# A change to a kernel

A Trainium2 kernel in raw Bass. Each change is traced through the code before it is run; then its result is given, and at the end why.

## The inputs

From the reference program:

~~~python
kernel_name = 'mk_sandwich_d1_jaxref_r8_9dc564'
~~~

The reference program's inputs, by name, type and shape:

~~~text
L0_attn_x: float32 [8, 256, 128]
L0_attn_W_qkv: float32 [128, 384]
L0_attn_b_qkv: float32 [384]
L0_attn_W_out: float32 [128, 128]
L0_attn_b_out: float32 [128]
L0_attn_rel_bias: float32 [257, 16]
L0_ffn_w1_w: float32 [512, 128]
L0_ffn_w1_s: float32 [512]
L0_ffn_w2_w: float32 [512, 128]
L0_ffn_w2_s: float32 [512]
L0_ffn_h1_w: float32 [512, 512]
L0_ffn_h1_s: float32 [512]
L0_ffn_h2_w: float32 [512, 512]
L0_ffn_h2_s: float32 [512]
L0_ffn_w3_w: float32 [128, 512]
L0_ffn_w3_s: float32 [128]
~~~

## The kernel

This version passes the check below. Parts that the changes do not touch are left out, as marked.

~~~python
import concourse.bass as bass
from concourse import mybir
from contextlib import ExitStack
F32 = mybir.dt.float32
F32R = mybir.dt.float32r
I32 = mybir.dt.int32
AX = mybir.AxisListType
ALU = mybir.AluOpType
ACT = mybir.ActivationFunctionType
B, S, D = 8, 256, 128
H, DK = 16, 8
HID = 512
P = 128
EPS = 1e-5
TOK = B * S
NT = TOK // P
TPB = S // P
MAX_REL = 128
REL = 2 * MAX_REL + 1
WIN = P + S
EXT = WIN + P - 1
CH = 512
NCH = TOK // CH
TPC = CH // P
BPC = CH // S
NK = HID // P
PAIRS = H // 2
GROUPS = H // 4
HALF = H // 2
PARTS = 4
KROWS = PARTS * DK
VC = DK + 1
PRING = 4
RANGES = 2
RPAIRS = PAIRS // RANGES
# ... lines 36 to 43 left out
def windows(ap, start, step, count, width):
    return bass.AP(tensor=ap.tensor, offset=ap.offset + start, ap=[list(ap.ap[0]), [step, count], [1, width]])
def pair_windows(ap, s):
    return bass.AP(tensor=ap.tensor, offset=ap.offset + 2 * s * WIN,
                   ap=[list(ap.ap[0]), [WIN, 2], [P, 2], [1, S]])
def reverse(ap):
    n = ap.shape[-1]
    return bass.AP(tensor=ap.tensor, offset=ap.offset + n - 1, ap=[list(ap.ap[0]), [-1, n]])
def reverse_rows(ap):
    (row, m), (_, n) = ap.ap[1], ap.ap[2]
    return bass.AP(tensor=ap.tensor, offset=ap.offset + n - 1, ap=[list(ap.ap[0]), [row, m], [-1, n]])
def build(nc, x, wq, wk, wv, bq, bk, bv, wo, bo, ext, w1, s1, w2, s2, h1, h1s, h2, h2s, w3, w3s,
          ident_in, out):
    ctx = ExitStack()
    with ctx:
        def sb(name, shape, dt=F32):
            return ctx.enter_context(nc.sbuf_tensor(name, shape, dt))
        def sem(name):
            return ctx.enter_context(nc.semaphore(name))
        ident = sb("ident", [P, P])
        identr = sb("identr", [P, P], F32R)
        wq_sb = sb("wq_sb", [P, D])
        wk_sb = sb("wk_sb", [P, D])
        wv_sb = sb("wv_sb", [P, D])
        wo_sb = sb("wo_sb", [P, D])
        bq_sb = sb("bq_sb", [P, 2])
        bv_bc = sb("bv_bc", [P, D])
        bo_bc = sb("bo_bc", [P, D])
# ... lines 72 to 78 left out
        xT = sb("xT", [P, CH])
# ... lines 80 to 84 left out
        qk_hi = [parts[:, 0, :, :] for parts in qk_parts]
        qk_lo = [parts[:, 1, :, :] for parts in qk_parts]
        raw = sb("raw", [P, H, WIN])
# ... lines 88 to 92 left out
        q_rows = room[:, rows_at:rows_at + 2 * PAIRS * S].rearrange("p (a h n) -> p a h n", a=2, h=PAIRS)
        k_rows = room[:, rows_at + 2 * PAIRS * S:rows_at + 4 * PAIRS * S].rearrange(
            "p (a h n) -> p a h n", a=2, h=PAIRS)
        g_parts = room[:, 0:2 * NK * CH * GSLOTS].rearrange("p (a q k n) -> p a q k n", a=2, q=GSLOTS, k=NK)
        a1_parts = room[:, 2 * NK * CH * GSLOTS:2 * NK * CH * (GSLOTS + 1)].rearrange(
            "p (a k n) -> p a k n", a=2, k=NK)
# ... lines 99 to 108 stand in the diff
        onT = sb("onT", [P, S])
        y_and_z = sb("y_and_z", [P, 2 * TPB * D])
        y = y_and_z[:, 0:TPB * D].rearrange("p (t d) -> p t d", t=TPB)
        z = y_and_z[:, TPB * D:2 * TPB * D].rearrange("p (t d) -> p t d", t=TPB)
        w_low_max = sb("w_low_max", [P, WCOLS // WPIECE])
# ... lines 114 to 118 left out
        gate = raw[:, :, :].rearrange("p h c -> p (h c)")[:, 0:2 * CH].rearrange("p (a n) -> p a n", a=2)
        y3T = y_and_z[:, 0:CH]
        x_norm = (xn, y_and_z[:, :].rearrange("p (t d) -> p t d", t=TPC))
        place = [ctx.enter_context(nc.psum_tensor(f"place{i}", [P, 2, 2 * S], F32)) for i in range(3)]
        pv = ctx.enter_context(nc.psum_tensor("pv", [P, 512], F32))
# ... lines 124 to 150 stand in the diff
        var_set = sem("var_set")
        rstd_set = sem("rstd_set")
        xn_set = sem("xn_set")
        xnT_ready = sem("xnT_ready")
        xT_set = sem("xT_set")
# ... lines 156 to 162 stand in the diff
        parts_out = [sem(f"parts_out{c}") for c in range(NCH)]
        rows_in = [[sem(f"rows_in{r}{p}") for p in range(2)] for r in range(RANGES)]
        mrow_in = [sem(f"mrow_in{r}") for r in range(RANGES)]
        ms_ready = sem("ms_ready")
        ms_read = sem("ms_read")
        mT_ready = sem("mT_ready")
        mrow_set = sem("mrow_set")
# ... lines 170 to 216 left out
        block = ctx.enter_context(nc.Block())
        def layer_parts(c, i, k):
# ... lines 219 to 227 stand in the diff
            return sum(piece * WPIECE >= at for at in (W2, W_H1, W_H2, W3))
        WPIECES = WCOLS // WPIECE
# ... lines 230 to 232 left out
        GPLACE = (0, 1, 1, 0)
        def biases_by(pairs, b, s):
# ... lines 235 to 242 stand in the diff
            if i + SHARED < B * PAIRS:
                eng.wait_ge(ms_read, i + SHARED + 1)
            else:
                eng.wait_ge(exp_done, i - 2)
# ... lines 247 to 302 stand in the diff
            matrices = ((W1, w1), (W2, w2), (W_H1, h1), (W_H2, h2), (W3, w3))
            for b in range(B):
                if b > 0:
                    load_mrow(b, 1)
                if 1 <= b <= len(matrices):
                    at, src = matrices[b - 1]
                    sp.dma_start(w_lo[:, at:at + src.shape[-1]], src).then_inc(ffn_w_in[b - 1], 16)
                if b + 2 < B:
                    sp.wait_ge(st_ready, b * PAIRS + RPAIRS)
# ... lines 312 to 314 left out
                if b + 2 < B:
                    sp.wait_ge(st_ready, b * PAIRS + PAIRS)
                    load_rows(b + 2, 1)
            ov = out.rearrange("(t p) d -> p t d", p=P)
            for c in range(NCH):
                sp.wait_ge(out_set, c + 1)
                sp.dma_start(ov[:, c * TPC:(c + 1) * TPC, :], xs[:, c * TPC:(c + 1) * TPC, :]).then_inc(out_done, 16)
# ... lines 322 to 346 stand in the diff
                                        table_hi[:, 2 * s:2 * s + 2, :].bitcast(F32),
                                        ALU.subtract).then_inc(table_lo_set, 1)
            for b in range(B - 2):
                inv_std(b * 2 + NCH + 1, TPB)
                inv_std(b * 2 + NCH + 2, TPB)
            def weights_low(piece):
                cols = slice(piece * WPIECE, (piece + 1) * WPIECE)
                pool.wait_ge(w_hi_set, piece + 1)
                nc.gpsimd.tensor_tensor(w_lo[:, cols], w_lo[:, cols], w_hi[:, cols].bitcast(F32),
                                        ALU.subtract).then_inc(w_lo_set, 1)
            def gate_low(c):
                for k in range(0, NK, 2):
                    pool.wait_ge(g_hi_act, c * (NK // 2) + k // 2 + 1)
                    hi, lo = layer_parts(c, 1, k)
                    nc.gpsimd.tensor_tensor(lo, act_f[:, GPLACE[c], k, :], hi.bitcast(F32),
                                            ALU.subtract).then_inc(g_lo_pool, 1)
# ... lines 363 to 369 left out
            inv_std((B - 1) * 2 + NCH + 1, TPB)
            inv_std((B - 1) * 2 + NCH + 2, TPB)
            gate_low(3)
            for c in range(NCH):
# ... lines 374 to 380 stand in the diff
                last.then_inc(dve_order, 1)
                dve.wait_ge(dve_order, base + 1)
# ... lines 383 to 387 left out
                nc.vector.tensor_scalar(var, var, EPS, None, ALU.add).then_inc(var_set, 1)
# ... lines 389 to 391 left out
            def x_moments(c):
                dve.wait_ge(x_in[c], 16)
                moments(lambda t: xs[:, c * TPC + t, :], TPC, c * 2, c * TPC)
            def x_normalize(c):
                dve.wait_ge(rstd_set, c + 1)
                if c >= 2:
                    dve.wait_ge(xnT_ready, c - 1)
# ... lines 399 to 428 stand in the diff
                    mx[:, s // RPAIRS, :, :, s % RPAIRS].rearrange("p i k -> p k i"),
                    tile_of(b * PAIRS + s)[:, :, :].rearrange("p k (i n) -> p k i n", i=TPB),
                    AX.X, ALU.max, negate=True).then_inc(ms_read, 1)
            def write_bias(i):
                wait_score_place(dve, i)
                nc.vector.tensor_copy(tile_of(i)[:, :, :].rearrange("p k (j n) -> p k j n", j=2),
                                      pair_windows(raw[:, :, :], i % PAIRS)).then_inc(bias_set_dve, 1)
            base = POST_MOMENTS
            def weigh(b, it):
                dve.wait_ge(o_ready, b * TPB + it + 1)
                heads = misc[:, :].rearrange("p (h c) -> p h c", h=H)
                n = b * 6 + base + 1 + it
                nc.vector.reciprocal(rsum[:, :], heads[:, :, DK]).then_inc(dve_order, 1)
                dve.wait_ge(dve_order, n)
                nc.vector.tensor_tensor(
                    on[:, it, :].rearrange("p (h d) -> p h d", h=H), heads[:, :, 0:DK],
                    rsum[:, :].rearrange("p (h o) -> p h o", o=1).broadcast_to((P, H, DK)),
                    ALU.mult).then_inc(on_set, 1)
            def attn_moments(b):
                dve.wait_ge(y_ready, b + 1)
                nc.vector.tensor_tensor(y[:, :, :], misc[:, 0:TPB * D].rearrange("p (t d) -> p t d", t=TPB),
                                        bo_bc[:, :].rearrange("p (o d) -> p o d", o=1).broadcast_to((P, TPB, D)),
                                        ALU.add).then_inc(y_read, 1)
                dve.wait_ge(y_read, b + 1)
                moments(lambda t: y[:, t, :], TPB, b * 6 + base + 2)
            def residual(b):
                dve.wait_ge(rstd_set, b * 2 + NCH + 1)
# ... lines 456 to 470 left out
            def z_low(b):
                dve.wait_ge(z_hi_set, b + 1)
                tok = slice(b * S, (b + 1) * S)
                nc.vector.tensor_tensor(z_parts[:, 1, tok], misc[:, 0:S], z_parts[:, 0, tok].bitcast(F32),
                                        ALU.subtract).then_inc(z_lo_set, 1)
            def weights_low(piece):
# ... lines 477 to 479 left out
                else:
                    dve.wait_ge(w_hi_set, piece + 1)
                    nc.vector.tensor_tensor(w_lo[:, cols], w_lo[:, cols], w_hi[:, cols].bitcast(F32),
                                            ALU.subtract).then_inc(w_lo_dve, 1)
                    dve.wait_ge(w_lo_dve, piece - POOL_PIECES + 1)
                nc.vector.tensor_reduce(w_low_max[:, piece:piece + 1], w_lo[:, cols], AX.X, ALU.max,
# ... lines 486 to 491 stand in the diff
                    if b + 1 < B:
                        maxima(b + 1, s)
# ... lines 494 to 496 left out
                    if s + 2 in BY_DVE:
# ... lines 498 to 503 stand in the diff
                        if s == 4:
# ... lines 505 to 514 left out
            nc.vector.tensor_reduce(w_low_any[:, :], bank[0][0:1, 0:P], AX.X, ALU.max).then_inc(w_low_any_set, 1)
            base3 = base + 6 * B
            def layer_low(c, i, tiles=range(NK)):
                for k in tiles:
                    dve.wait_ge((a1_hi_set, a2_hi_set)[i], c * NK + (k + 1))
                    hi, lo = layer_parts(c, i, k)
                    nc.vector.tensor_tensor(lo, act_f[:, i, k, :], hi.bitcast(F32),
                                            ALU.subtract).then_inc((a1_lo_set, a2_lo_set)[i], 1)
# ... lines 523 to 559 left out
            def last_norm(c):
                dve.wait_ge(y3_set, c + 1)
                moments(lambda t: xn[:, t, :], TPC, c * 2 + base3)
                dve.wait_ge(rstd_set, c + (NCH + 2 * B + 1))
# ... lines 564 to 568 left out
                nc.vector.tensor_tensor(xc, xc, xn[:, :, :], ALU.add).then_inc(out_set, 1)
            last_norm(0)
            for c in range(2, NCH):
                layer_low(c, 0)
                layer_low(c, 1)
                last_norm(c - 1)
# ... lines 575 to 617 stand in the diff
                    act.wait_ge(mrow_in[r], b * MROW_DMAS * 16)
                nc.scalar.copy(mrow[:, r, :], misc[0:2 * RPAIRS, 0:S]).then_inc(mrow_set, 1)
            minus_max(0, 0)
            def probabilities(b, s):
                act.wait_ge(st_ready, b * PAIRS + (s + 1))
                if not (b == 0 and s < PRING):
                    act.wait_ge(pv_ready, b * GROUPS + ((s - PRING) // 2 + 1))
                nc.scalar.activation(probs[:, s % PRING, :, :, :].rearrange("p k j n -> p (k j n)"),
                                     tile_of(b * PAIRS + s)[:, :, :].rearrange("p k n -> p (k n)"),
                                     ACT.Exp).then_inc(exp_done, 1)
            def write_bias(i):
                wait_score_place(act, i)
                nc.scalar.copy(tile_of(i)[:, :, :].rearrange("p k (j n) -> p k j n", j=2),
                               pair_windows(raw[:, :, :], i % PAIRS)).then_inc(bias_set, 1)
            def keep_weighted(b, g):
                act.wait_ge(pv_ready, b * GROUPS + (g + 1))
                nc.scalar.copy(oT[:, b % 2, g, :], reverse(pv[:, 0:S])).then_inc(oT_set, 1)
            def keep_onT(b):
                act.wait_ge(onT_ready, b + 1)
                nc.scalar.copy(onT[:, :], misc[:, 0:S]).then_inc(onT_set, 1)
            def keep_zT(b):
                act.wait_ge(zT_ready, b + 1)
                nc.scalar.copy(z_parts[:, 0, b * S:(b + 1) * S], misc[:, 0:S]).then_inc(z_hi_set, 1)
            def weights_high(piece):
# ... lines 642 to 648 stand in the diff
                    ahead = b * PAIRS + s + 1
                    if ahead < B * PAIRS and ahead % PAIRS in BY_ACT:
                        write_bias(ahead)
                    probabilities(b, s)
                    if s == 0:
# ... lines 654 to 659 stand in the diff
                        minus_max(b + 1, 0)
                    if s >= 2 and s % 2 == 0:
                        keep_weighted(b, s // 2 - 1)
                    if s == 7 and b > 0 and b + 1 < B:
                        if b == 1:
                            for c in range(NCH):
                                act.wait_ge(parts_out[c], PARTS_OUT)
# ... lines 667 to 673 left out
            def gates(c):
                def high(k):
                    act.wait_ge(gate_set, c * NK + (k + 1))
                    nc.scalar.copy(layer_parts(c, 1, k)[0], act_f[:, GPLACE[c], k, :]).then_inc(g_hi_act, 1)
                for k in range(NK):
# ... lines 679 to 681 left out
                    nc.scalar.activation(gate[:, k % 2, :], bank[GBANK[k % 2][0]], ACT.Silu,
                                         scale=hs[:, 0, k:k + 1]).then_inc(silu_done, 1)
# ... lines 684 to 688 left out
            def layer(c, i, first=False):
                ready, done, hi_set, lo_set = ((a1_ready, a1_set, a1_hi_set, a1_lo_set),
                                               (a2_ready, a2_set, a2_hi_set, a2_lo_set))[i]
                for k in range(NK):
# ... lines 693 to 695 left out
                    nc.scalar.activation(act_f[:, i, k, :], bank[HBANK[i][k]], ACT.Gelu,
                                         scale=hs[:, 2 + i, k:k + 1]).then_inc(done, 1)
# ... lines 698 to 727 left out
            keep_y3T(NCH - 1)
            keep_y3(NCH - 1)
# ... lines 730 to 766 stand in the diff
                        mm(tile_of(b * PAIRS + s)[:, half, it * S:(it + 1) * S],
                           rows(q_rows, b, half, s)[:, it * P:(it + 1) * P], rows(k_rows, b, half, s),
                           start=(it == 0), stop=False, skip_group_check=True)
            def max_bias(b, s):
                if b == 0 and s % 2 == 0:
                    pe.wait_ge(table_hi_set, s // 2 + 1)
                for half in range(2):
                    last = mm(tile_of(b * PAIRS + s)[:, half, :], identr[:, :],
                              windows(table_hi[:, 2 * s + half, :], 0, P, 2, S),
                              start=False, stop=True, skip_group_check=True)
                last.then_inc(ms_ready, 1)
            def maxima_T(b, r):
                pe.wait_ge(ms_read, b * PAIRS + RPAIRS * (r + 1))
                for it in range(TPB):
                    last = nc.tensor.transpose(misc[0:2 * RPAIRS, it * P:(it + 1) * P],
                                               mx[:, r, it, :, :].rearrange("p k s -> p (k s)"), ident[:, :])
                last.then_inc(mT_ready, 1)
            def scores(b, s):
                if s % RPAIRS == 0:
                    pe.wait_ge(mrow_in[s // RPAIRS], (b + 1) * MROW_DMAS * 16)
                tile = tile_of(b * PAIRS + s)
                if s in BY_PE:
                    wait_score_place(pe, b * PAIRS + s)
                elif s in BY_DVE:
                    pe.wait_ge(bias_set_dve, biases_by(BY_DVE, b, s))
                else:
                    pe.wait_ge(bias_set, biases_by(BY_ACT, b, s))
                for j in range(2):
                    for half in range(2):
                        last = mm(tile[:, half, j * S:(j + 1) * S],
                                  rows(k_rows, b, half, s)[:, j * P:(j + 1) * P], rows(q_rows, b, half, s),
                                  start=(s in BY_PE and j == 0), stop=False, skip_group_check=True)
                if s not in BY_PE:
                    last.then_inc(st_ready, 1)
            def score_bias(b, s):
                if b == 0:
                    pe.wait_ge(table_lo_set, BY_PE.index(s) + 1)
                for half in range(2):
                    for part in (table_hi[:, 2 * s + half, :], table_lo[:, LOW_AT_SLOT[2 * s + half], :]):
                        last = mm(tile_of(b * PAIRS + s)[:, half, :], identr[:, :], windows(part, 0, P, 2, S),
                                  start=False, stop=True, skip_group_check=True)
                last.then_inc(st_ready, 1)
            def weighted(b, g):
                pe.wait_ge(exp_done, b * PAIRS + (2 * g + 2))
                if b * GROUPS + g > 0:
                    pe.wait_ge(oT_set, b * GROUPS + g)
# ... lines 813 to 817 left out
            def back(b, it):
                if it == 0:
                    pe.wait_ge(oT_set, b * GROUPS + GROUPS)
                else:
                    pe.wait_ge(on_set, b * TPB + it)
# ... lines 823 to 826 left out
            def heads_T(b):
                pe.wait_ge(on_set, b * TPB + TPB)
# ... lines 829 to 831 left out
            def project(b):
                pe.wait_ge(onT_set, b + 1)
                for it in range(TPB):
                    last = mm(misc[:, it * P:(it + 1) * P], onT[:, it * P:(it + 1) * P], wo_sb[:, :],
                              start=True, stop=True)
                last.then_inc(y_ready, 1)
            def norm_T(b):
                pe.wait_ge(z_set, b + 1)
# ... lines 840 to 860 stand in the diff
                        max_scores(b + 1, s)
# ... lines 862 to 864 left out
                    if s == 0:
# ... lines 866 to 869 left out
                        if b == 0:
                            pe.wait_ge(mrow_set, 1)
# ... lines 872 to 875 left out
                    if b > 0:
                        if s == 1:
                            pe.wait_ge(mrow_set, b * RANGES + 2)
# ... lines 879 to 881 left out
                        if s == 3:
# ... lines 883 to 891 stand in the diff
                    if s == 7 and b > 0 and more:
                        pe.wait_ge(mrow_set, b * RANGES + 3)
# ... lines 894 to 898 left out
            pe.wait_ge(exp_done, B * PAIRS)
            mm(bank[0][0:1, 0:P], w_low_top[:, :], ident[:, :], start=True, stop=True).then_inc(w_low_row, 1)
# ... lines 901 to 909 left out
            def columns(at, j, k, width):
# ... lines 911 to 993 left out
def kernel(**inputs):
# ... lines 995 to 1006 left out
    weights = lambda m: m.T.reshape(NK, P, -1).transpose(1, 0, 2).reshape(P, -1)
# ... lines 1008 to 1026 left out
~~~

## The check

Each version is built for the chip and then run in the instruction-level simulator with its race detector on. The run must end, and the outputs must be finite and agree with the reference within bounds. A version can fail by a data race, a semaphore race, a deadlock, NaN or inf, wrong values, a read of memory that it has not written, or a refusal by the build. The simulator fills memory that was never written with NaN and refuses most reads of bytes that still belong to an earlier tile.

## Change 1, to the kernel above

~~~diff
--- before.py
+++ after.py
@@ -99,10 +99,12 @@
         vx = sb("vx", [P, NT, H, VC])
         mx = sb("mx", [P, RANGES, TPB, 2, RPAIRS])
         mrow = sb("mrow", [2 * RPAIRS, RANGES, S], F32R)
-        zeros = sb("zeros", [RPAIRS, S], F32R)
+        zeros = sb("zeros", [2 * PAIRS, S], F32R)
+        ones = sb("ones", [2 * PAIRS, S], F32R)
+        blank = sb("blank", [P, P], F32R)
         ring = sb("ring", [P, PRING * 4 * S])
         probs = ring[:, :].rearrange("p (a k j n) -> p a k j n", a=PRING, k=2, j=2)
-        qk_f = ring[:, 0:4 * CH].rearrange("p (a i n) -> p a i n", a=2, i=2)
+        xT_of = (ring[:, 0:CH], xT[:, :], ring[:, 0:CH], xT[:, :])
         oT = sb("oT", [P, 2, GROUPS, S])
         rsum = sb("rsum", [P, H])
         on = sb("on", [P, TPB, D])
@@ -124,27 +126,29 @@
         misc = ctx.enter_context(nc.psum_tensor("misc", [P, 512], F32))
         bank = [place[0][:, 0, :], place[0][:, 1, :], place[1][:, 0, :], place[1][:, 1, :],
                 place[2][:, 0, :], place[2][:, 1, :], pv[:, :], misc[:, :]]
-        TBANK, QBANK, KBANK = (0, 4), (1, 5), (2, 7)
+        TBANK, QBANK, KBANK, VBANK = (0, 4, 0, 7), (1, 5, 1, 7), (2, 7, 7, 7), (3, 6, 6, 7)
+        LATE = NCH - 1
         GBANK = ((0, 1), (2, 3))
         HBANK = ((4, 5, 6, 4), (5, 6, 4, 5))
         def tile_of(i):
-            return place[(i + 1) % 3]
+            return place[1 + i % 2 if i < PAIRS else (i + 1) % 3]
         SHARED = PAIRS - 2
-        q_dram = nc.dram_tensor("q_parts", (2, P, TOK), F32, kind="Internal").ap()
-        k_dram = nc.dram_tensor("k_parts", (3, P, TOK), F32, kind="Internal").ap()
+        q_dram = nc.dram_tensor("q_parts", (PARTS, P, TOK), F32, kind="Internal").ap()
+        k_dram = nc.dram_tensor("k_parts", (PARTS, P, TOK), F32, kind="Internal").ap()
         x_in = [sem(f"x_in{c}") for c in range(NCH)]
         ident_loaded = sem("ident_loaded")
         qkv_w_in = sem("qkv_w_in")
+        bv_in = sem("bv_in")
         out_w_in = sem("out_w_in")
         raw_in = [sem(f"raw_in{i}") for i in range(GROUPS)]
         scales_in = sem("scales_in")
         ffn_w_in = [sem(f"ffn_w_in{i}") for i in range(5)]
         const_set = sem("const_set")
-        psum_zeroed = sem("psum_zeroed")
+        blank_set = sem("blank_set")
         bq_scaled = sem("bq_scaled")
         identr_set = sem("identr_set")
         ones_set = sem("ones_set")
-        zeros_set = sem("zeros_set")
+        extra_in = sem("extra_in")
         table_hi_set = sem("table_hi_set")
         table_lo_set = sem("table_lo_set")
         dve_order = sem("dve_order")
@@ -156,7 +160,6 @@
         q_ready = sem("q_ready")
         k_ready = sem("k_ready")
         v_ready = sem("v_ready")
-        qk_f_set = sem("qk_f_set")
         qk_hi_set = sem("qk_hi_set")
         qk_lo_set = sem("qk_lo_set")
         v_set = sem("v_set")
@@ -219,9 +222,10 @@
             if i == 0:
                 return a1_parts[:, 0, k, :], a1_parts[:, 1, k, :]
             return g_parts[:, 0, c % GSLOTS, k, :], g_parts[:, 1, c % GSLOTS, k, :]
-        ROW_DMAS = 2 * PARTS + 2
+        ROW_DMAS = 4
+        ZERO_DMAS = 2
         MROW_DMAS = 2
-        PARTS_OUT = 5 * 16
+        PARTS_OUT = 8 * 16
         POST_MOMENTS = 2 * NCH
         scale = float(1.0 / DK ** 0.5)
         def matrix_of(piece):
@@ -235,8 +239,8 @@
             return b * len(pairs) + sum(i <= s for i in pairs)
         BY_ACT = tuple(s for s in range(PAIRS) if s not in BY_PE + BY_DVE)
         def wait_max_place(eng, i):
-            if 3 <= i <= PAIRS:
-                eng.wait_ge(ms_read, i - 2)
+            if 2 <= i < PAIRS:
+                eng.wait_ge(ms_read, i - 1)
             elif i > PAIRS:
                 eng.wait_ge(exp_done, i - PAIRS)
         def wait_score_place(eng, i):
@@ -247,56 +251,63 @@
         @block.sync
         def _(sp):
             xv = x.rearrange("(t p) d -> p t d", p=P)
-            for c, (dst, src) in enumerate(((ident, ident_in), (wq_sb, wq), (wk_sb, wk), (wv_sb, wv))):
+            for c in range(NCH):
                 sp.dma_start(xs[:, c * TPC:(c + 1) * TPC, :], xv[:, c * TPC:(c + 1) * TPC, :]).then_inc(x_in[c], 16)
-                sp.dma_start(dst[:, :], src).then_inc(ident_loaded if c == 0 else qkv_w_in, 16)
+                if c == 0:
+                    sp.dma_start(ident[:, :], ident_in).then_inc(ident_loaded, 16)
+            for g in range(GROUPS):
+                sp.dma_start(raw[:, 4 * g:4 * g + 4, :],
+                             bass.AP(tensor=ext.tensor, offset=4 * g * EXT,
+                                     ap=[[1, P], [EXT, 4], [1, WIN]])).then_inc(raw_in[g], 16)
+            sp.wait_ge(ones_set, 2)
+            for half in range(2):
+                to = 64 * half + KROWS
+                sp.dma_start(q_rows[to:to + 1, :, :, :].bitcast(F32), zeros[:, :].bitcast(F32)).then_inc(extra_in, 16)
+                sp.dma_start(k_rows[to:to + 1, :, :, :].bitcast(F32), ones[:, :].bitcast(F32)).then_inc(extra_in, 16)
             def store_parts(c):
                 tok = slice(c * CH, (c + 1) * CH)
-                sp.wait_ge(qk_hi_set, c * 2 + 2)
-                sp.dma_start(q_dram[0, :, tok], qk_hi[c][:, 0, :].bitcast(F32)).then_inc(parts_out[c], 16)
-                for plane in (0, 2):
-                    sp.dma_start(k_dram[plane, :, tok], qk_hi[c][:, 1, :].bitcast(F32)).then_inc(parts_out[c], 16)
-                sp.wait_ge(qk_lo_set, c * 2 + 2)
-                sp.dma_start(q_dram[1, :, tok], qk_lo[c][:, 0, :].bitcast(F32)).then_inc(parts_out[c], 16)
-                sp.dma_start(k_dram[1, :, tok], qk_lo[c][:, 1, :].bitcast(F32)).then_inc(parts_out[c], 16)
+                for i, (dram, hi_planes, lo_planes) in enumerate(((q_dram, (0, 2), (1, 3)), (k_dram, (0, 3), (1, 2)))):
+                    sp.wait_ge(qk_hi_set, c * 2 + i + 1)
+                    for plane in hi_planes:
+                        sp.dma_start(dram[plane, :, tok], qk_hi[c][:, i, :].bitcast(F32)).then_inc(parts_out[c], 16)
+                    sp.wait_ge(qk_lo_set, c * 2 + i + 1)
+                    for plane in lo_planes:
+                        sp.dma_start(dram[plane, :, tok], qk_lo[c][:, i, :].bitcast(F32)).then_inc(parts_out[c], 16)
             def zero_rows(b, r):
                 for half in range(2):
                     to = 64 * half + KROWS
                     sp.dma_start(q_rows[to:to + 1, b % 2, r * RPAIRS:(r + 1) * RPAIRS, :].bitcast(F32),
-                                 zeros[:, :].bitcast(F32)).then_inc(rows_in[r][b % 2], 16)
+                                 zeros[0:RPAIRS, :].bitcast(F32)).then_inc(rows_in[r][b % 2], 16)
             def load_rows(b, r):
                 if b % BPC == 0 and r == 0:
                     sp.wait_ge(parts_out[b // BPC], PARTS_OUT)
                 if b >= 2:
                     zero_rows(b, r)
                 for half in range(2):
-                    for c in range(0, PARTS, 2):
-                        to = 64 * half + DK * c
-                        for rows, dram, part in ((q_rows, q_dram, 0), (k_rows, k_dram, c // 2)):
-                            src = bass.AP(tensor=dram.tensor,
-                                          offset=(part * P + half * HALF + r * RPAIRS) * TOK + b * S,
-                                          ap=[[H * TOK, 2 * DK], [TOK, RPAIRS], [1, S]])
-                            sp.dma_start(rows[to:to + 2 * DK, b % 2, r * RPAIRS:(r + 1) * RPAIRS, :].bitcast(F32),
-                                         src).then_inc(rows_in[r][b % 2], 16)
+                    to = 64 * half
+                    for rows, dram in ((q_rows, q_dram), (k_rows, k_dram)):
+                        src = bass.AP(tensor=dram.tensor, offset=(half * HALF + r * RPAIRS) * TOK + b * S,
+                                      ap=[[H * TOK, KROWS], [TOK, RPAIRS], [1, S]])
+                        sp.dma_start(rows[to:to + KROWS, b % 2, r * RPAIRS:(r + 1) * RPAIRS, :].bitcast(F32),
+                                     src).then_inc(rows_in[r][b % 2], 16)
             def load_mrow(b, r):
                 sp.wait_ge(mrow_set, b * RANGES + r + 1)
                 for half in range(2):
                     to = 64 * half + KROWS
                     sp.dma_start(q_rows[to:to + 1, b % 2, r * RPAIRS:(r + 1) * RPAIRS, :].bitcast(F32),
                                  mrow[half * RPAIRS:(half + 1) * RPAIRS, r, :].bitcast(F32)).then_inc(mrow_in[r], 16)
-            sp.wait_ge(zeros_set, 1)
-            for b in range(2):
-                for r in range(RANGES):
-                    zero_rows(b, r)
             store_parts(0)
             for r in range(RANGES):
                 load_rows(0, r)
-            for c in range(1, NCH):
-                store_parts(c)
             load_rows(1, 0)
+            store_parts(1)
             load_mrow(0, 0)
             load_rows(1, 1)
+            store_parts(2)
             load_mrow(0, 1)
+            for dst, src in ((wo_sb[:, :], wo), (bo_bc[:, :], bo.broadcast_to((P, D)))):
+                sp.dma_start(dst, src).then_inc(out_w_in, 16)
+            store_parts(LATE)
             for dst, src in ((hs[:, 0, :], s1), (hs[:, 1, :], s2), (hs[:, 2, :], h1s), (hs[:, 3, :], h2s),
                              (w3s_sb[:, :], w3s)):
                 sp.dma_start(dst, src).then_inc(scales_in, 16)
@@ -322,25 +333,17 @@
             sp.wait_ge(out_done, NCH * 16)
         @block.gpsimd
         def _(pool):
-            def ones_rows(parity):
-                for half in range(2):
-                    r = 64 * half + KROWS
-                    nc.gpsimd.memset(k_rows[r:r + 1, parity, :, :].bitcast(F32), 1.0).then_inc(ones_set, 1)
-                    pool.wait_ge(ones_set, 2 * parity + half + 1)
             nc.gpsimd.memset(mhalf[:, :], -0.5).then_inc(const_set, 1)
-            nc.gpsimd.memset(zeros[:, :].bitcast(F32), 0.0).then_inc(zeros_set, 1)
-            pool.wait_ge(const_set, 1)
-            ones_rows(0)
+            nc.gpsimd.memset(zeros[:, :].bitcast(F32), 0.0).then_inc(ones_set, 1)
+            nc.gpsimd.memset(ones[:, :].bitcast(F32), 1.0).then_inc(ones_set, 1)
+            nc.gpsimd.memset(vx[:, :, :, DK:VC], 1.0).then_inc(const_set, 1)
+            pool.wait_ge(const_set, 2)
             def inv_std(n, width, at=0):
                 pool.wait_ge(var_set, n)
                 nc.gpsimd.tensor_tensor(rstd[:, at:at + width], mv[:, at:at + width, 1], mhalf[:, 0:width],
                                         ALU.pow).then_inc(rstd_set, 1)
             for c in range(NCH):
                 inv_std(c + 1, TPC, c * TPC)
-                if c == 0:
-                    nc.gpsimd.memset(vx[:, :, :, DK:VC], 1.0).then_inc(const_set, 1)
-            pool.wait_ge(qk_lo_set, 2 * NCH)
-            ones_rows(1)
             for i, s in enumerate(BY_PE):
                 pool.wait_ge(table_hi_set, s // 2 + 1)
                 nc.gpsimd.tensor_tensor(table_lo[:, 2 * i:2 * i + 2, :], raw[:, 2 * s:2 * s + 2, :],
@@ -374,7 +377,7 @@
                 inv_std(c + NCH + 2 * B + 1, TPC)
         @block.vector
         def _(dve):
-            nc.vector.memset(pv[:, :], 0.0).then_inc(psum_zeroed, 1)
+            nc.vector.memset(blank[:, :].bitcast(F32), 0.0).then_inc(blank_set, 1)
             def moments(src, tiles, base, at=0):
                 for t in range(tiles):
                     last = nc.vector.bn_stats(stats[:, t, :], src(t))
@@ -399,30 +402,45 @@
                 for t in range(TPC):
                     last = normalize(x_norm[c % 2][:, t, :], xs[:, c * TPC + t, :], t, c * TPC)
                 last.then_inc(xn_set, 1)
+            def q_and_k_low(c, i):
+                dve.wait_ge(qk_hi_set, c * 2 + (i + 1))
+                src = bank[(QBANK, KBANK)[i][c]].rearrange("p (b n) -> p b n", b=BPC)
+                nc.vector.scalar_tensor_tensor(
+                    out=qk_lo[c][:, i, :].rearrange("p (b n) -> p b n", b=BPC),
+                    in0=reverse_rows(src) if i == 0 else src, scalar=bq_sb[:, i:i + 1],
+                    in1=qk_hi[c][:, i, :].bitcast(F32).rearrange("p (b n) -> p b n", b=BPC),
+                    op0=ALU.add, op1=ALU.subtract).then_inc(qk_lo_set, 1)
+            def keep_v(c):
+                dve.wait_ge(v_ready, c + 1)
+                if c == 0:
+                    dve.wait_ge(const_set, 2)
+                    dve.wait_ge(bv_in, 16)
+                nc.vector.tensor_tensor(
+                    vx[:, c * TPC:(c + 1) * TPC, :, 0:DK],
+                    bank[VBANK[c]].rearrange("p (t h d) -> p t h d", t=TPC, h=H),
+                    bv_bc[:, :].rearrange("p (o h d) -> p o h d", o=1, h=H).broadcast_to((P, TPC, H, DK)),
+                    ALU.add).then_inc(v_set, 1)
             x_moments(0)
             x_normalize(0)
+            dve.wait_ge(qkv_w_in, 80)
+            nc.vector.tensor_scalar(wq_sb[:, :], wq_sb[:, :], scale, None, ALU.mult).then_inc(bq_scaled, 1)
+            nc.vector.tensor_scalar(bq_sb[:, 0:1], bq_sb[:, 0:1], scale, None, ALU.mult).then_inc(bq_scaled, 1)
             x_moments(1)
-            x_normalize(1)
-            x_moments(2)
-            dve.wait_ge(qkv_w_in, 96)
-            nc.vector.tensor_scalar(bq_sb[:, 0:1], bq_sb[:, 0:1], scale, None, ALU.mult).then_inc(bq_scaled, 1)
-            x_moments(3)
             dve.wait_ge(ident_loaded, 16)
             nc.vector.tensor_copy(identr[:, :], ident[:, :]).then_inc(identr_set, 1)
-            for c in range(NCH):
-                if c + 2 < NCH:
-                    x_normalize(c + 2)
-                dve.wait_ge(v_ready, c + 1)
-                dve.wait_ge(const_set, 2)
-                nc.vector.tensor_tensor(
-                    vx[:, c * TPC:(c + 1) * TPC, :, 0:DK],
-                    bank[3].rearrange("p (t h d) -> p t h d", t=TPC, h=H),
-                    bv_bc[:, :].rearrange("p (o h d) -> p o h d", o=1, h=H).broadcast_to((P, TPC, H, DK)),
-                    ALU.add).then_inc(v_set, 1)
-                for i in range(2):
-                    dve.wait_ge(qk_hi_set, c * 2 + (i + 1))
-                    nc.vector.tensor_tensor(qk_lo[c][:, i, :], qk_f[:, c % 2, i, :],
-                                            qk_hi[c][:, i, :].bitcast(F32), ALU.subtract).then_inc(qk_lo_set, 1)
+            x_normalize(1)
+            q_and_k_low(0, 0)
+            q_and_k_low(0, 1)
+            x_moments(2)
+            keep_v(0)
+            x_normalize(2)
+            q_and_k_low(1, 0)
+            q_and_k_low(1, 1)
+            keep_v(1)
+            x_moments(3)
+            q_and_k_low(2, 0)
+            q_and_k_low(2, 1)
+            keep_v(2)
             def maxima(b, s):
                 dve.wait_ge(ms_ready, b * PAIRS + s + 1)
                 nc.vector.tensor_reduce(
@@ -486,6 +504,7 @@
                                         apply_absolute_value=True).then_inc(w_low_max_set, 1)
             for s in range(PAIRS):
                 maxima(0, s)
+            x_normalize(LATE)
             dve.wait_ge(out_w_in, 32)
             for b in range(B):
                 for s in range(PAIRS):
@@ -498,6 +517,11 @@
                         if b == 0:
                             dve.wait_ge(raw_in[(s + 2) // 2], 16)
                         write_bias(b * PAIRS + s + 2)
+                    if b == 0:
+                        if s in (2, 3):
+                            q_and_k_low(LATE, s - 2)
+                        if s == 4:
+                            keep_v(LATE)
                     if b > 0:
                         if s in (1, 2):
                             weigh(b - 1, s - 1)
@@ -575,43 +599,33 @@
             last_norm(NCH - 1)
         @block.scalar
         def _(act):
-            for dst, src in ((bq_sb[:, 0:1], bq), (bq_sb[:, 1:2], bk), (bv_bc, bv.broadcast_to((P, D)))):
+            for dst, src in ((wq_sb, wq), (wk_sb, wk), (wv_sb, wv), (bq_sb[:, 0:1], bq), (bq_sb[:, 1:2], bk)):
                 act.dma_start(dst[:, :], src).then_inc(qkv_w_in, 16)
-            for dst, src in ((wo_sb, wo), (bo_bc, bo.broadcast_to((P, D)))):
-                act.dma_start(dst[:, :], src).then_inc(out_w_in, 16)
+            act.dma_start(bv_bc[:, :], bv.broadcast_to((P, D))).then_inc(bv_in, 16)
             act.wait_ge(const_set, 1)
             nc.scalar.activation(table_loaded[:, :], mhalf[:, 0:1], ACT.Exp)
-            act.wait_ge(x_in[1], 16)
-            for g in range(GROUPS):
-                act.dma_start(raw[:, 4 * g:4 * g + 4, :],
-                              bass.AP(tensor=ext.tensor, offset=4 * g * EXT,
-                                      ap=[[1, P], [EXT, 4], [1, WIN]])).then_inc(raw_in[g], 16)
-            act.wait_ge(qkv_w_in, 96)
             def keep_xT(c):
                 act.wait_ge(xnT_ready, c + 1)
-                if c > 0:
-                    act.wait_ge(v_ready, c)
-                nc.scalar.copy(xT[:, :], bank[TBANK[c % 2]]).then_inc(xT_set, 1)
+                if c >= 2:
+                    act.wait_ge(v_ready, c - 1)
+                nc.scalar.copy(xT_of[c], bank[TBANK[c]]).then_inc(xT_set, 1)
+            def q_and_k_high(c, i):
+                act.wait_ge((q_ready, k_ready)[i], c + 1)
+                src = bank[(QBANK, KBANK)[i][c]].rearrange("p (b n) -> p b n", b=BPC)
+                nc.scalar.activation(qk_hi[c][:, i, :].rearrange("p (b n) -> p b n", b=BPC),
+                                     reverse_rows(src) if i == 0 else src, ACT.Identity,
+                                     bias=bq_sb[:, i:i + 1]).then_inc(qk_hi_set, 1)
             def table_high(g):
                 act.wait_ge(raw_in[g], 16)
                 nc.scalar.copy(table_hi[:, 4 * g:4 * g + 4, :], raw[:, 4 * g:4 * g + 4, :]).then_inc(table_hi_set, 1)
-            keep_xT(0)
-            act.wait_ge(bq_scaled, 1)
-            for c in range(NCH):
-                if c >= 2:
-                    act.wait_ge(qk_lo_set, (c - 1) * 2)
-                for i, (ready, banks) in enumerate(((q_ready, QBANK), (k_ready, KBANK))):
-                    act.wait_ge(ready, c + 1)
-                    src = bank[banks[c % 2]].rearrange("p (b n) -> p b n", b=BPC)
-                    nc.scalar.activation(qk_f[:, c % 2, i, :].rearrange("p (b n) -> p b n", b=BPC),
-                                         reverse_rows(src) if i == 0 else src, ACT.Identity,
-                                         bias=bq_sb[:, i:i + 1], scale=scale if i == 0 else 1.0).then_inc(qk_f_set, 1)
-                if c + 1 < NCH:
-                    keep_xT(c + 1)
+            for c in range(LATE):
+                keep_xT(c)
+                if c == 0:
+                    act.wait_ge(bq_scaled, 2)
                 for i in range(2):
-                    act.wait_ge(qk_f_set, c * 2 + (i + 1))
-                    nc.scalar.copy(qk_hi[c][:, i, :], qk_f[:, c % 2, i, :]).then_inc(qk_hi_set, 1)
+                    q_and_k_high(c, i)
                 table_high(c)
+            table_high(GROUPS - 1)
             def minus_max(b, r):
                 act.wait_ge(mT_ready, b * RANGES + r + 1)
                 if b > 0:
@@ -642,7 +656,7 @@
                 act.wait_ge(ffn_w_in[matrix_of(piece)], 16)
                 cols = slice(piece * WPIECE, (piece + 1) * WPIECE)
                 nc.scalar.copy(w_hi[:, cols], w_lo[:, cols]).then_inc(w_hi_set, 1)
-            act.wait_ge(qk_lo_set, 2 * NCH)
+            act.wait_ge(v_ready, LATE)
             write_bias(0)
             for b in range(B):
                 for s in range(PAIRS):
@@ -654,6 +668,11 @@
                         if b > 0:
                             keep_weighted(b - 1, GROUPS - 1)
                         minus_max(b, 1)
+                    if b == 0:
+                        if s == 1:
+                            keep_xT(LATE)
+                        if s in (2, 3):
+                            q_and_k_high(LATE, s - 2)
                     if s == 3 and b > 0:
                         keep_onT(b - 1)
                     if s == 5 and b + 1 < B:
@@ -730,37 +749,47 @@
         @block.tensor
         def _(pe):
             mm = nc.tensor.matmul
-            pe.wait_ge(ident_loaded, 16)
+            def stream(o, weights, columns, count):
+                for _ in range(count):
+                    mm(o[:, 0:2 * P], weights[:, :], windows(columns[:, :], 0, 0, 2, P), start=True, stop=True,
+                       skip_group_check=True)
             def x_T(c):
                 pe.wait_ge(xn_set, c + 1)
-                if c >= 2:
-                    pe.wait_ge(xT_set, c - 1)
                 for t in range(TPC):
-                    last = nc.tensor.transpose(bank[TBANK[c % 2]][:, t * P:(t + 1) * P], x_norm[c % 2][:, t, :],
+                    last = nc.tensor.transpose(bank[TBANK[c]][:, t * P:(t + 1) * P], x_norm[c % 2][:, t, :],
                                                ident[:, :])
                 last.then_inc(xnT_ready, 1)
-            x_T(0)
-            for c in range(NCH):
-                if c + 1 < NCH:
-                    x_T(c + 1)
+            def q_and_k(c, i):
+                w, ready = ((wq_sb, q_ready), (wk_sb, k_ready))[i]
+                mm(bank[(QBANK, KBANK)[i][c]], w[:, :], xT_of[c], start=True, stop=True).then_inc(ready, 1)
+            def v(c):
+                for t in range(TPC):
+                    last = mm(bank[VBANK[c]][:, t * P:(t + 1) * P], xT_of[c][:, t * P:(t + 1) * P], wv_sb[:, :],
+                              start=True, stop=True)
+                last.then_inc(v_ready, 1)
+            pe.wait_ge(blank_set, 1)
+            stream(bank[3], blank, blank, 28)
+            pe.wait_ge(ident_loaded, 16)
+            for c in range(LATE):
+                if c == 2:
+                    pe.wait_ge(qk_lo_set, 1)
+                x_T(c)
                 pe.wait_ge(xT_set, c + 1)
                 if c == 0:
-                    pe.wait_ge(qkv_w_in, 96)
-                if c >= 2:
-                    pe.wait_ge(qk_f_set, (c - 1) * 2)
-                mm(bank[QBANK[c % 2]], wq_sb[:, :], xT[:, :], start=True, stop=True).then_inc(q_ready, 1)
-                mm(bank[KBANK[c % 2]], wk_sb[:, :], xT[:, :], start=True, stop=True).then_inc(k_ready, 1)
-                if c > 0:
-                    pe.wait_ge(v_set, c)
-                for t in range(TPC):
-                    last = mm(bank[3][:, t * P:(t + 1) * P], xT[:, t * P:(t + 1) * P], wv_sb[:, :],
-                              start=True, stop=True)
-                last.then_inc(v_ready, 1)
+                    pe.wait_ge(qkv_w_in, 80)
+                    pe.wait_ge(bq_scaled, 1)
+                q_and_k(c, 0)
+                if c == 2:
+                    pe.wait_ge(qk_lo_set, 4)
+                q_and_k(c, 1)
+                if c == 2:
+                    pe.wait_ge(v_set, 2)
+                v(c)
             def rows(r, b, half, s):
                 return r[64 * half:64 * half + KROWS + 1, b % 2, s, :]
             def max_scores(b, s):
                 if s % RPAIRS == 0:
-                    pe.wait_ge(rows_in[s // RPAIRS][b % 2], (b // 2 + 1) * ROW_DMAS * 16)
+                    pe.wait_ge(rows_in[s // RPAIRS][b % 2], ((b // 2 + 1) * ROW_DMAS + b // 2 * ZERO_DMAS) * 16)
                 wait_max_place(pe, b * PAIRS + s)
                 for it in range(TPB):
                     for half in range(2):
@@ -840,21 +869,23 @@
                 for it in range(TPB):
                     last = nc.tensor.transpose(misc[:, it * P:(it + 1) * P], z[:, it, :], ident[:, :])
                 last.then_inc(zT_ready, 1)
-            pe.wait_ge(qk_f_set, 2 * NCH)
-            pe.wait_ge(v_set, NCH)
+            pe.wait_ge(qk_lo_set, 2)
+            pe.wait_ge(v_set, 1)
             pe.wait_ge(identr_set, 1)
-            pe.wait_ge(ones_set, 2)
+            pe.wait_ge(extra_in, 4 * 16)
             for s in range(PAIRS):
+                if s == 1:
+                    pe.wait_ge(xT_set, 2)
+                    pe.wait_ge(qk_lo_set, 3)
                 max_scores(0, s)
                 max_bias(0, s)
                 if s == RPAIRS:
+                    pe.wait_ge(qk_lo_set, 6)
                     maxima_T(0, 0)
             pe.wait_ge(out_w_in, 32)
-            pe.wait_ge(psum_zeroed, 1)
+            pe.wait_ge(v_set, LATE)
             for b in range(B):
                 more = b + 1 < B
-                if b == 0:
-                    pe.wait_ge(ones_set, 4)
                 for s in range(PAIRS):
                     scores(b, s)
                     if more:
@@ -883,9 +914,22 @@
                             heads_T(b - 1)
                         if s == 4:
                             project(b - 1)
+                    if b == 0:
+                        if s == 1:
+                            pe.wait_ge(mrow_set, 2)
+                            x_T(LATE)
+                        if s == 2:
+                            pe.wait_ge(xT_set, NCH)
+                            q_and_k(LATE, 0)
+                        if s == 3:
+                            pe.wait_ge(qk_lo_set, 2 * NCH - 1)
+                            q_and_k(LATE, 1)
+                        if s == 4:
+                            pe.wait_ge(qk_lo_set, 2 * NCH)
+                            v(LATE)
                     if s == 5 and more:
                         if b == 0:
-                            pe.wait_ge(mrow_set, 2)
+                            pe.wait_ge(v_set, NCH)
                         else:
                             pe.wait_ge(y_read, b)
                         maxima_T(b + 1, 0)
~~~

### Trace

1. The hunks in order.
   - Buffers: `zeros` and `ones` [16,256], `blank` [128,128]; `qk_f` goes and `xT_of` alternates `ring` with `xT`.
   - Banks: per-chunk tables, LATE = 3, `tile_of` gets a case for i < 8, four planes per DRAM buffer, and semaphores `bv_in`, `blank_set`, `extra_in`.
   - Counts: ROW_DMAS 4, ZERO_DMAS 2, PARTS_OUT 128; new thresholds in `wait_max_place`.
   - SP: raw loads and fills of rows 32 and 96; stores interleaved with `load_rows` and `load_mrow`; the wo and bo loads move here.
   - Pool: memsets of the constants, no `ones_rows`.
   - DVE: `q_and_k_low` from PSUM, `keep_v`, chunk 3 late.
   - ACT: loads wq, wk, wv, bq, bk, bv; no longer loads wo or bo; `q_and_k_high`, chunk 3 inside b = 0.
   - PE: warm-up stream, chunks 0 to 2 early, chunk 3 inside b = 0.

2. Counts first. `store_parts` issues 2 tensors x (2 hi + 2 lo) = 8 DMAs, so 128 agrees with PARTS_OUT. `load_rows` issues 2 halves x 2 tensors = 4. For b = 2 two zero DMAs are added: 4 + 2 + 4 = 10, and the wait gives 2·4 + 1·2 = 10. For b = 6 it is 16 + 6 = 22, and the loads give 4 + 3·6 = 22. `extra_in` receives four increments of 16 and is waited at 64. `qkv_w_in` has five loads and is waited at 80. All agree.

3. Do the new fills match in size? `q_rows[to:to+1, :, :, :]` is 2·8·256 = 4096 elements, and `zeros[:, :]` is 16·256 = 4096. SP waits `ones_set` 2, both memsets. PE waits `extra_in` 64 before any max score, so the later mrow write into the same row follows transitively through `mrow_set`. Closed.

4. `const_set`: ACT waits 1 while the second Pool memset may already be issued. The Trainium skill's GPSIMD page makes an instruction complete when all eight cores have finished; the queue is FIFO, and mhalf's memset comes first. This leaves little doubt, though no wait separates the two increments.

5. Prologue banks. Chunk 0 uses T0, Q1, K2, V3; chunk 1 uses T4, Q5, K7, V6; chunk 2 uses T0, Q1, K7, V6.
   - `x_T(2)` reuses bank 0 after PE has waited `xT_set` 1 and 2.
   - Q(2) reuses bank 1 after `qk_lo_set` 1.
   - K(2) reuses bank 7 after `qk_lo_set` 4.
   - V(2) reuses bank 6 after `v_set` 2.
   - `max_scores(0,0)` takes place[1] (banks 2, 3) after `qk_lo_set` 2 and `v_set` 1.
   - s = 1 takes place[2] (banks 4, 5) after `xT_set` 2 and `qk_lo_set` 3.
   - `maxima_T(0,0)` writes bank 7 after `qk_lo_set` 6.
   
   All of these are covered.

6. Is `xT_of[2]`, the ring, safe? `keep_xT(2)` waits `v_ready` 1, so chunk 0's last read is complete. The first exp into the ring comes after ACT's `v_ready` 3. Weight scaling: PE waits `bq_scaled` 1, the wq multiply, and ACT waits 2, the bias. Closed.

7. Maxima of batch 0: i = 2 waits `ms_read` 1 and shares place[1] with i = 0; i = 7 waits 6 and shares place[2] with i = 5. That pairing is right.

8. Now the moved load of wo and bo. The increments of `out_w_in` formerly came from `act.dma_start(...)` near the top of ACT. They are removed, and SP now issues them after `load_mrow(0, 1)`. Who waits? Can SP reach the load before PE enters its loop?

9. `load_mrow(0, 1)` begins with `sp.wait_ge(mrow_set, b * RANGES + r + 1)` = 2. `mrow_set` is incremented in `minus_max`. The first call, `minus_max(0, 0)`, gives 1. The second is `minus_max(b, 1)` under `if s == 0:` in ACT's main loop, after `probabilities(b, s)`.

10. `probabilities(0, 0)` waits `st_ready` 0·8 + 1 = 1. `st_ready` is incremented in `scores` or `score_bias`, both called on PE inside the batch loop, behind the wait for `out_w_in` 32. The cycle is therefore:
    - PE: `out_w_in` >= 32, given by SP after `load_mrow(0,1)`;
    - SP: `mrow_set` >= 2, given by ACT after `probabilities(0,0)`;
    - ACT: `st_ready` >= 1, given by PE past its wait.
    
    Could some other instruction supply a value? The prologue has no score instruction, and its only transposition of maxima is `maxima_T(0, 0)`. ACT's former `out_w_in` loop is deleted, and SP's is the only printed increment. Each engine's stream is in order, so no later instruction can overtake.

11. Do the earlier parts let every engine reach that point? SP passes `store_parts(0)`, `load_rows(0, …)` and `store_parts(1)`. `load_mrow(0,0)` needs `mrow_set` 1, which needs `maxima_T(0,0)` after `ms_read` 4, with no use of wo. `store_parts(2)` needs `qk_lo_set` 6, which DVE posts before the maxima. SP then stops at `mrow_set` 2. The cycle holds on every schedule.

12. The remaining place is `tile_of` in the main loop. With b = 0, score 4 uses place[1], and max 12 uses (12+1) % 3 = 1, also place[1]. PE runs `scores(0,4)` and then `max_scores(1,4)`, which for its place waits only `exp_done` 4, the exp of score 3. Score 4 would be overwritten before its exp is ordered. Likewise score 2 in place[1] waits `ms_read` 9, while max 9 sits there and needs 10. That is a real race, but it lies past the `out_w_in` wait.

13. Ranking: the cycle over `out_w_in`, `mrow_set` and `st_ready` is certain and stands before the first main-loop score. The PSUM race of step 12 is never reached. The forecast is a run that stops with PE, DVE, SP and ACT waiting.

Verdict before the run: it deadlocks (chance of passing: 2 in 100).

### Result

The version deadlocked.

~~~text
DeadlockException: Deadlock detected!
simulate(): machine quiescent with 21 timeline(s) still parked — deadlock:
  core 0 I-1212: parked on SemWait { wait: SyncWait { sync_type: semaphore, id: 152, ant_name: Some("st_ready"), wait_mode: sem_ge_imm, wait_value: Some(1), wait_reg: None }, receive_overhead_ns: 8 }
  core 0 I-123: parked on SemWait { wait: SyncWait { sync_type: semaphore, id: 151, ant_name: Some("mrow_set"), wait_mode: sem_ge_imm, wait_value: Some(2), wait_reg: None }, receive_overhead_ns: 0 }
  core 0 I-2049: parked on SemWait { wait: SyncWait { sync_type: semaphore, id: 107, ant_name: Some("out_w_in"), wait_mode: sem_ge_imm, wait_value: Some(32), wait_reg: None }, receive_overhead_ns: 12 }
  core 0 I-305: parked on SemWait { wait: SyncWait { sync_type: semaphore, id: 127, ant_name: Some("var_set"), wait_mode: sem_ge_imm, wait_value: Some(5), wait_reg: None }, receive_overhead_ns: 35 }
[cut]
~~~

## Trying a fix

Steps 8 to 10 found this fault: `out_w_in` 32, `mrow_set` 2 and `st_ready` 1 are its three waits. The message is cut. SP must issue wo and bo before `load_mrow(0, 1)`. Step 12's batch-0 `tile_of` clash also needs repair: only maxima should avoid place[0].

~~~diff
--- before.py
+++ after.py
@@ -132,5 +132,7 @@
         HBANK = ((4, 5, 6, 4), (5, 6, 4, 5))
         def tile_of(i):
-            return place[1 + i % 2 if i < PAIRS else (i + 1) % 3]
+            return place[(i + 1) % 3]
+        def max_tile_of(i):
+            return place[1 + i % 2] if i < PAIRS else tile_of(i)
         SHARED = PAIRS - 2
         q_dram = nc.dram_tensor("q_parts", (PARTS, P, TOK), F32, kind="Internal").ap()
@@ -305,7 +307,7 @@
             load_rows(1, 1)
             store_parts(2)
-            load_mrow(0, 1)
             for dst, src in ((wo_sb[:, :], wo), (bo_bc[:, :], bo.broadcast_to((P, D)))):
                 sp.dma_start(dst, src).then_inc(out_w_in, 16)
+            load_mrow(0, 1)
             store_parts(LATE)
             for dst, src in ((hs[:, 0, :], s1), (hs[:, 1, :], s2), (hs[:, 2, :], h1s), (hs[:, 3, :], h2s),
@@ -446,5 +448,5 @@
                 nc.vector.tensor_reduce(
                     mx[:, s // RPAIRS, :, :, s % RPAIRS].rearrange("p i k -> p k i"),
-                    tile_of(b * PAIRS + s)[:, :, :].rearrange("p k (i n) -> p k i n", i=TPB),
+                    max_tile_of(b * PAIRS + s)[:, :, :].rearrange("p k (i n) -> p k i n", i=TPB),
                     AX.X, ALU.max, negate=True).then_inc(ms_read, 1)
             def write_bias(i):
@@ -794,5 +796,5 @@
                 for it in range(TPB):
                     for half in range(2):
-                        mm(tile_of(b * PAIRS + s)[:, half, it * S:(it + 1) * S],
+                        mm(max_tile_of(b * PAIRS + s)[:, half, it * S:(it + 1) * S],
                            rows(q_rows, b, half, s)[:, it * P:(it + 1) * P], rows(k_rows, b, half, s),
                            start=(it == 0), stop=False, skip_group_check=True)
@@ -801,5 +803,5 @@
                     pe.wait_ge(table_hi_set, s // 2 + 1)
                 for half in range(2):
-                    last = mm(tile_of(b * PAIRS + s)[:, half, :], identr[:, :],
+                    last = mm(max_tile_of(b * PAIRS + s)[:, half, :], identr[:, :],
                               windows(table_hi[:, 2 * s + half, :], 0, P, 2, S),
                               start=False, stop=True, skip_group_check=True)
~~~

The two `out_w_in` increments no longer depend on `mrow_set` 2. Scores regain the three-place rotation: score 0 follows max 6 at `ms_read` 7, score 1 follows max 7 at 8, and score 2 follows max 8 at 9. Max 9 follows score 0 at `exp_done` 1, so no threshold changes. The load buffers and totals stay the same. The remaining risk is a hazard of the late chunk on `misc` or in a left-out line, which the deadlock hid. Chance of passing: 82 in 100.

The patched version passed the check.

The run confirms that the patched version ends with right values and no race in the simulator; it was not run on a chip. The SP move cures the wait cycle. What it gives up is that `load_mrow(0, 1)` now queues behind two loads. Delaying the `out_w_in` waits to `project(0)` and `attn_moments(0)` would also break the cycle. No run tested the `max_tile_of` hunks alone, so only the recount shows that they were needed.

## Why change 1 failed

The rule comes from the code: a wait in an in-order stream cannot depend on work behind itself. Before the change, ACT issued the `wo` and `bo` loads near its top, ahead of its first wait, so no score could hold them back.

The tiles have their own rule, also from the code: a place may be rewritten only where its last read is ordered before the write. One rotation for scores and maxima used to make the thresholds fit.

A chip would hang too, since the Trainium skill's page "Debugging Trainium Hangs" lists unsatisfiable semaphore waits as a cause of hangs; not run.

The trace in hindsight. Step 10 decided it, with steps 8 and 9 supplying the links. They hold, and the message confirms their waits.

Step 12's second fault recounts correctly: both of its pairs share place[1] and lack the needed wait. The deadlock came before it could show, and the patched version mends it together with the first, so no run showed it by itself.

Step 4's doubt about `const_set` had no part in the deadlock. The patched version leaves those lines as they were, and the simulator raised nothing there. Both increments come from Pool's own memsets, which complete in queue order, so the later one is ordered after the one that ACT's wait counted.

To carry over. When a load moves to another queue, list every wait that now stands before it on that queue, and follow each to its increment. If one of those increments lies behind a consumer's wait for the load, the kernel deadlocks.
